# A change to a kernel

A Trainium2 kernel in raw Bass. Each change is traced through the code before it is run; then its result is given, and at the end why.

## The inputs

From the reference program:

~~~python
kernel_name = 'mk_flamingo_gated_d1_seqx_r4_81cfc3'
~~~

The reference program's inputs, by name, type and shape:

~~~text
x: float32 [16, 256, 512]
ctx_2048: float32 [16, 256, 512]
g_xattn: float32 [1]
g_ffn: float32 [1]
L0_xattn_Wi: float32 [1536, 16]
L0_xattn_bi: float32 [16]
L0_xattn_Wf: float32 [1536, 16]
L0_xattn_bf: float32 [16]
L0_xattn_ln_scale: float32 [512]
L0_ffn_input_ids: int32 [4, 256]
L0_ffn_gate_w: float32 [16, 512]
L0_ffn_gate_b: float32 [16]
L0_ffn_W1: float32 [16, 352, 512]
L0_ffn_W3: float32 [16, 352, 512]
L0_ffn_W2: float32 [16, 512, 352]
L0_ffn_Ws1: float32 [352, 512]
L0_ffn_Ws3: float32 [352, 512]
L0_ffn_Ws2: float32 [512, 352]
~~~

## The kernel

This version passes the check below. Parts that the changes do not touch are left out, as marked.

~~~python
from contextlib import ExitStack
import numpy as np
import concourse.bass as bass
from concourse import mybir
F32 = mybir.dt.float32
F32R = mybir.dt.float32r
BF16 = mybir.dt.bfloat16
U32 = mybir.dt.uint32
ACT = mybir.ActivationFunctionType
ALU = mybir.AluOpType
AX = mybir.AxisListType
P = 128
B, S, D = 16, 256, 512
NH, DH = 16, 32
NT = B * S // P
DC = D // P
E, FI, CAP = 16, 352, 256
# ... lines 18 to 20 left out
LN_EPS, CELL_EPS = 1e-5, 1e-6
SCALE = float(DH) ** -0.5
MASKED = -1e30
# ... lines 24 to 26 left out
    def __init__(self, eng, sem):
        self.eng, self.sem, self.n, self.base = eng, sem, 0, 0
    def link(self, ins):
        self.n += 1
        ins.then_inc(self.sem, 1)
        self.eng.wait_ge(self.sem, self.base + self.n)
    def enter(self, i, per):
        self.static = self.n + self.base
        self.base, self.n, self.per = i * per + self.static, 0, per
    def leave(self, rounds):
        assert self.n == self.per, (self.n, self.per)
        self.base, self.n = 0, self.static + self.per * rounds
class Pools:
    def __init__(self, nc, ctx):
        self.nc, self.ctx = nc, ctx
    def sb(self, name, shape, dt=F32):
        return self.ctx.enter_context(self.nc.sbuf_tensor(name, shape, dt))
    def ps(self, name, shape, dt=F32):
        return self.ctx.enter_context(self.nc.psum_tensor(name, shape, dt))
    def sem(self, name):
        return self.ctx.enter_context(self.nc.semaphore(name))
# ... lines 48 to 96 left out
def norm_project_stage(nc, g, d, first):
    tag = "g" if first else "r"
    PAIRS = B // 2
    with ExitStack() as ctx:
# ... lines 101 to 107 left out
        psT = [a.ps(f"{tag}psT{k}", [P, DC, S]) for k in range(2)]
        psG = [a.ps(f"{tag}psG{k}", [P, 512]) for k in range(2)]
        psF = [a.ps(f"{tag}psF{k}", [P, 512]) for k in range(2)]
        chain, var_ready, rs_ready, xn_ready, turned, xt_ready, projected, part_ready, folded, kept = map(
            a.sem, [f"{tag}_{n}" for n in ("chain", "var_ready", "rs_ready", "xn_ready", "turned", "xt_ready",
                                           "projected", "part_ready", "folded", "kept")])
# ... lines 114 to 127 left out
        def run(eng, step, drain, chain=None, per=0):
            for r in range(R0):
                step(0, r, False)
            with eng.Fori(0, LOOPS) as i:
                if chain:
                    chain.enter(i, per)
                for r in range(R0, R0 + 2):
                    step(i, r, False)
                if chain:
                    chain.leave(LOOPS)
            step(LOOPS, R0, True)
            drain(LOOPS, R0)
# ... lines 140 to 181 left out
        def _(dve):
# ... lines 183 to 211 left out
            def step(i, r, is_last):
                if not is_last:
                    measure(i, r + 1)
                norm(i, r)
            run(dve, step, lambda i, r: None, ch, 2 * 3)
        @block.gpsimd
        def _(pool):
            def step(i, r, is_last):
                p, s = 2 * i + r, r % 2
                pool.wait_ge(var_ready, p + 1)
                if r >= 2:
                    pool.wait_ge(xn_ready, p - 1)
                nc.gpsimd.tensor_tensor(g.rs_stage[:, s, :], var[:, s, :], g.neghalf[:, 0:4], ALU.pow).then_inc(rs_ready, 1)
            run(pool, step, lambda i, r: None)
        @block.tensor
        def _(pe):
# ... lines 228 to 269 left out
            def step(i, r, is_last):
                turn(i, r)
                if r >= 1:
                    fold(i, r - 1)
                project(i, r)
            run(pe, step, fold)
        @block.scalar
        def _(act):
# ... lines 278 to 280 left out
            def copy(i, r):
                p = 2 * i + r
                for k in range(2):
# ... lines 284 to 287 left out
                    nc.scalar.activation(xT[k][:, :, :], psT[k][:, :, :], ACT.Copy).then_inc(xt_ready, 1)
                    if first:
                        nc.scalar.activation(g.qT_all[:, bass.ds(n * DC, DC), :], psT[k][:, :, :],
                                             ACT.Copy).then_inc(emptied, 1)
            def sums(i, r):
                p = 2 * i + r
                for k in range(2):
# ... lines 295 to 298 left out
                    nc.scalar.activation(part[k][:, :], psG[k][:, 0:S], ACT.Copy).then_inc(part_ready, 1)
            def keep(i, r):
                p = 2 * i + r
                for k in range(2):
                    n = 2 * p + k
                    act.wait_ge(folded, n + 1)
                    if first:
                        if r >= 1:
                            act.wait_ge(stored[k], 32 * p)
                        out, src = gst[k][:, :], psF[k][0:2 * NH, 0:S]
                    else:
                        out, src = g.logits[:, bass.ds(2 * n, 2), :], psF[k][:, 0:2 * E].rearrange("p (j e) -> p j e", e=E)
                    nc.scalar.activation(out, src, ACT.Copy).then_inc(kept, 1)
# ... lines 312 to 314 left out
            def step(i, r, is_last):
                if first and r >= 1 and not is_last:
                    load_c(2 * i + r + 1, (r + 1) % 2)
                copy(i, r)
                if r >= 1:
                    keep(i, r - 1)
                sums(i, r)
# ... lines 322 to 326 left out
    c.link(nc.vector.scalar_tensor_tensor(out=poly, in0=poly, scalar=0.5, in1=e, op0=ALU.subtract, op1=ALU.mult))
    c.link(nc.vector.scalar_tensor_tensor(out=poly, in0=poly, scalar=1.0, in1=e, op0=ALU.add, op1=ALU.mult))
    c.link(nc.vector.copy_predicated(log_u, mask.bitcast(U32), poly))
def gate_stage(nc, g, d):
    with ExitStack() as ctx:
        a = Pools(nc, ctx)
        e, lu, poly, mask, f = [a.sb("g" + n, [P, 2, S]) for n in ("e", "lu", "poly", "mask", "f")]
        ones = a.sb("gones", [P, S])
        head = a.sb("ghead", [P, 2, 2, S])
        F = a.sb("gF", [P, 2, S])
        am = a.sb("gam", [P, 2, 2, S])
        M = a.sb("gM", [P, 2, S])
        m = a.sb("gm", [P, 2, S])
# ... lines 340 to 346 stand in the diff
        head_in = [a.sem(f"gt_head_in{k}") for k in range(2)]
        block = ctx.enter_context(nc.Block())
        @block.vector
        def _(dve):
            c = Chain(dve, chain)
            nc.vector.memset(ones[:, :], 1.0)
            dve.wait_ge(tanh_ready, 1)
            nc.vector.tensor_scalar(g.coef[:, :], g.coef[:, :], g.tanh[:, 0:1], None, ALU.mult)
            for k in range(2):
                dve.wait_ge(head_in[k], 16)
                last = nc.vector.tensor_scalar(f[:, k, :], head[:, k, 1, :], g.bias[:, 1:2], None, ALU.add)
# ... lines 358 to 364 left out
            for k in range(2):
# ... lines 366 to 371 left out
                nc.vector.sem_inc(exps_go, 1)
                for q in range(3 if k == 1 else 0):
                    src = (am if q == 0 else rest)[:, k, :, :]
# ... lines 375 to 377 left out
            nc.vector.sem_inc(parts_ready, 1)
# ... lines 379 to 382 left out
        def _(act):
            nc.scalar.activation(g.tanh[:, :], g.branch[:, :], ACT.Tanh).then_inc(tanh_ready, 1)
            act.wait_ge(abs_ready, 1)
            nc.scalar.activation(e[:, :, :], poly[:, :, :], ACT.Exp, scale=-1.0).then_inc(e_ready, 1)
            act.wait_ge(e_ready, 1)
            nc.scalar.activation(lu[:, :, :], e[:, :, :], ACT.Ln, bias=1.0).then_inc(e_ready, 1)
            for k in range(2):
                act.wait_ge(exps_go, k + 1)
                nc.scalar.activation(ex[:, k, 0, :], am[:, k, 0, 0:P], ACT.Exp, bias=am[:, k, 1, P - 1:P])
                nc.scalar.activation(ex[:, k, 1, :], am[:, k, 1, P:S], ACT.Exp, bias=M[:, k, P - 1:P])
                nc.scalar.activation(ex[:, k, 2:4, :].rearrange("p a t -> p (a t)"), m[:, k, :], ACT.Exp,
                                     scale=-1.0).then_inc(exps, 1)
                for q in range(3 if k == 0 else 0):
                    if q > 0:
                        act.wait_ge(rest_ready, q)
                    nc.scalar.activation(parts[:, 0, :, q, :], (am if q == 0 else rest)[:, 0, :, :],
                                         ACT.Copy).then_inc(part_made, 1)
        @block.tensor
# ... lines 401 to 408 stand in the diff
            nc.gpsimd.memset(g.aml[:, :, :], 1.0)
            nc.gpsimd.memset(g.amr[:, :, :], 1.0)
            for q in range(2):
                pool.wait_ge(part_made, q + 1)
                nc.gpsimd.tensor_tensor(rest[:, 0, :, :], (am if q == 0 else rest)[:, 0, :, :], parts[:, 0, :, q, :],
                                        ALU.subtract).then_inc(rest_ready, 1)
        @block.sync
        def _(sp):
# ... lines 417 to 463 stand in the diff
            with eng.Fori(0, LOOPS) as i:
                if chain_obj:
                    chain_obj.enter(i, per)
                for r in range(R0, R0 + RPL):
                    step(i, r, False)
                if chain_obj:
# ... lines 470 to 772 stand in the diff
        ab, e, lu, mask, sp, score, sel, tmp, pos = [a.sb("rt_" + n, [P, NT, E]) for n in
                                                     ("ab", "e", "lu", "mask", "sp", "score", "sel", "tmp", "pos")]
        oh = a.sb("rt_oh", [P, 2, NT, E])
        chosen = a.sb("rt_chosen", [P, NT, E], BF16)
# ... lines 777 to 781 left out
        ps_before = a.ps("rt_before", [P, NT, E])
        ps_total = a.ps("rt_total", [P, NT, E])
        chain, abs_ready, e_ready, sp_ready, score_ready, chosen_ready, counted = map(
            a.sem, ["rt_" + n for n in ("chain", "abs", "e_ready", "sp_ready", "score_ready", "chosen_ready", "counted")])
        w_high, gk_ready, pool_chain = a.sem("rt_w_high"), a.sem("rt_gk"), a.sem("rt_pool")
# ... lines 787 to 792 left out
        def _(pool):
# ... lines 794 to 804 left out
            nc.gpsimd.tensor_tensor(gk[:, :, :], picked[:, :, :, 0], picked[:, :, :, 1], ALU.add).then_inc(gk_ready, 1)
        @block.vector
        def _(dve):
# ... lines 808 to 813 left out
            nc.vector.scalar_tensor_tensor(out=sp[:, :, :], in0=l, scalar=0.0, in1=lu[:, :, :], op0=ALU.max,
                                           op1=ALU.add).then_inc(sp_ready, 1)
# ... lines 816 to 829 left out
            nc.vector.tensor_tensor(chosen[:, :, :], oh[:, 0, :, :], oh[:, 1, :, :], ALU.add).then_inc(chosen_ready, 1)
# ... lines 831 to 834 left out
            flat = lambda x: x[:, :, :].rearrange("p e t -> p (e t)")
# ... lines 836 to 872 left out
def load13(sp, g, d, expert, c):
    src = (d.ws13T[c * P:(c + 1) * P, :] if expert is None else
# ... lines 875 to 889 left out
class FfnBuffers:
    def __init__(self, g, a):
# ... lines 892 to 903 left out
        self.psT = a.ps("f_psT", [P, DC, S])
        self.psH = [a.ps(f"f_psH{m}", [P, 2, S]) for m in range(FC)]
        self.psY = [a.ps(f"f_psY{j}", [P, D]) for j in range(2)]
def ffn_part(nc, g, d, b, a, kind, prev):
# ... lines 908 to 917 left out
    w13, w2, xrows, xs, hh, hs, sg, psT, psH, psY = b.w13, b.w2, b.xrows, b.xs, b.hh, b.hs, b.sg, b.psT, b.psH, b.psY
# ... lines 919 to 934 left out
    def run(eng, step, chain=None, per=0):
        for r in range(R0):
            step(0, r, False)
        with eng.Fori(0, LOOPS) as i:
            if chain:
                chain.enter(i, per)
            for r in range(R0, R0 + 2):
                step(i, r, False)
            if chain:
                chain.leave(LOOPS)
        step(LOOPS, R0, True)
# ... lines 946 to 955 left out
    def sync(sp, finish):
# ... lines 957 to 977 left out
        if shared:
            if sending:
                load_weights(sp, g, d, 0)
            if collecting:
# ... lines 982 to 985 left out
                def step(i, r, is_last):
                    q = 2 * i + r
                    if r >= 2:
                        leave(q + (FIRST - 2), 1, 2 * q - 1)
                    leave(q, 0, 2 * q if r >= 2 else q + 1)
# ... lines 991 to 1089 left out
        def step(i, r, is_last):
            hidden(i, r, 0)
            hidden(i, r, 1)
            if not is_last:
                turn(i, r + 1)
            hidden(i, r, 2)
            if r >= 1:
                back(i, r - 1)
# ... lines 1098 to 1133 left out
        def step(i, r, is_last):
            if not shared and r == 0:
                act.wait_ge(prev.s["h_done"], 3 * prev.COUNT)
                split13_high(i, 1)
            silu(i, r, 0)
            silu(i, r, 1)
            high(i, r, 0)
            if sending and is_last:
                part.after.split13_high(0, 0)
            if not is_last:
                split_x(i, r + 1)
            if not shared and r >= 1 and not is_last:
                split13_high(i, r + 1)
            silu(i, r, 2)
            high(i, r, 1)
            high(i, r, 2)
            if not shared or collecting and r == 0 and not is_last:
                split2(i, r)
            if not shared and r >= 1:
                stage(i, r - 1)
        run(act, step)
        return (lambda: None) if shared else (lambda: stage(END[0], END[1] - 1))
    def vector(dve, finish):
# ... lines 1157 to 1192 left out
        def add(i, r):
# ... lines 1194 to 1228 left out
        def step(i, r, is_last):
# ... lines 1230 to 1266 left out
        def drain():
            i, r = END
            q = 2 * i + r
            if shared:
                add(i, r - 1)
            if collecting:
                dve.wait_ge(s["y_taken"], 2 * q)
                collect(q + (FIRST - 2), 1, q - 1)
                collect(q + (FIRST - 1), 0, q + 1)
        run(dve, step, ch if collecting else None, 2 * 2)
        return drain
    def gpsimd(pool, finish):
# ... lines 1279 to 1298 left out
        def gather(k, n):
            pool.wait_ge(s["idx_ready"], n)
            held()
            for e in range(2):
                for j in range(2):
                    nc.gpsimd.indirect_dma_start(
                        out=got[k][:, e, j, :], out_offset=None, in_=d.yexp[:, :],
                        in_offset=bass.IndirectOffsetOnAxis(ap=gidx[k][:, e, j:j + 1], axis=0),
                        bounds_check=last_row, oob_is_err=False).then_inc(got_in[k], 16)
        def step(i, r, is_last):
            q = 2 * i + r
            for m in range(FC):
                if sending and m < 2:
                    scatter(i, r, 2 * m)
                    scatter(i, r, 2 * m + 1)
                rest(i, r, m)
                if collecting and r >= 2 and m == 0:
                    gather(1, 2 * q + 1)
            if collecting:
                gather(0, 2 * q + 2 if r >= 2 else q + 3)
# ... lines 1319 to 1339 left out
        send.after = experts
# ... lines 1341 to 1369 left out
def build(nc, d):
    with ExitStack() as ctx:
        a = Pools(nc, ctx)
        class g:
            xres = a.sb("xres", [P, NT, D])
            ident = a.sb("ident", [P, P])
            identb = a.sb("identb", [P, P], BF16)
            causal = a.sb("causal", [P, 4, P], BF16)
            before = a.sb("before", [P, P], BF16)
            onesb = a.sb("onesb", [P, P], BF16)
            neghalf = a.sb("neghalf", [P, NH])
# ... lines 1381 to 1384 left out
            coef = a.sb("coef", [P, D])
# ... lines 1386 to 1389 left out
            rs_all = a.sb("rs_all", [P, NT])
            idle = a.sb("idle", [P, 2])
            rs_stage = a.sb("rs_stage", [P, 2, 4])
            x_in = [a.sem(f"x_in{k}") for k in range(2)]
# ... lines 1394 to 1400 stand in the diff
                t = Pools(nc, gates)
                g.wg = t.sb("wg", [P, DC, 2 * NH])
                g.wc = t.sb("wc", [P, DC, 2 * NH])
                setup_stage(nc, g, d)
# ... lines 1405 to 1413 left out
        g.w_in = [a.sem(f"w_in{k}") for k in range(DC + 2)]
# ... lines 1415 to 1419 left out
def kernel(**inputs):
# ... lines 1421 to 1428 left out
    arrays = {
# ... lines 1430 to 1433 left out
        "ln_scale": v["L0_xattn_ln_scale"].reshape(1, D),
# ... lines 1435 to 1438 left out
    arrays = {k: _np.ascontiguousarray(a) for k, a in arrays.items()}
    ins = {name: nc.dram_tensor(name, a.shape, _mybir.dt.from_np(a.dtype), kind="ExternalInput").ap()
           for name, a in arrays.items()}
    program(nc, ins)
# ... lines 1443 to 1458 stand in the diff
~~~

## The check

Each version is built for the chip and then run in the instruction-level simulator with its race detector on. The run must end, and the outputs must be finite and agree with the reference within bounds. A version can fail by a data race, a semaphore race, a deadlock, NaN or inf, wrong values, a read of memory that it has not written, or a refusal by the build. The simulator fills memory that was never written with NaN and refuses most reads of bytes that still belong to an earlier tile.

## Change 1, to the kernel above

~~~diff
--- before.py
+++ after.py
@@ -340,7 +340,7 @@
         ex = a.sb("gex", [P, 2, 4, P])
         rest = a.sb("grest", [P, 2, 2, S])
         parts = a.sb("gparts", [P, 2, 2, 3, S], BF16)
-        psE = [a.ps(f"gpsE{k}", [P, 4, P]) for k in range(2)]
+        psE = [a.ps(f"gpsE{k}", [P, 3, P]) for k in range(2)]
         chain, abs_ready, e_ready, exps_go, exps, ex_turned, saved = map(
             a.sem, ["gt_" + n for n in ("chain", "abs", "e", "exps_go", "exps", "ex_turned", "saved")])
         parts_ready, tanh_ready, part_made, rest_ready = map(a.sem, ("gt_parts", "gt_tanh", "gt_part_made", "gt_rest"))
@@ -401,8 +401,8 @@
         def _(pe):
             for k in range(2):
                 pe.wait_ge(exps, k + 1)
-                for q in range(4):
-                    last = nc.tensor.transpose(psE[k][:, q, :], ex[:, k, q, :], g.ident[:, :])
+                for n, q in enumerate((0, 2, 3)):
+                    last = nc.tensor.transpose(psE[k][:, n, :], ex[:, k, q, :], g.ident[:, :])
                 last.then_inc(ex_turned, 1)
         @block.gpsimd
         def _(pool):
@@ -417,47 +417,54 @@
             for k in range(2):
                 sp.dma_start(head[:, k, :, :], d.gt.rearrange("w b h t -> (b h) w t")[k * P:(k + 1) * P]).then_inc(head_in[k], 16)
             for k in range(2):
+                sp.wait_ge(exps, k + 1)
+                sp.dma_start(d.em.rearrange("b h t -> (b h) t")[k * P:(k + 1) * P], ex[:, k, 1, :]).then_inc(saved, 16)
                 if k == 0:
                     sp.wait_ge(part_made, 3)
                 else:
                     sp.wait_ge(parts_ready, 1)
                 for w in range(2):
                     sp.dma_start(d.am[w].rearrange("q b h t -> (b h) q t")[k * P:(k + 1) * P], parts[:, k, w, :, :]).then_inc(saved, 16)
-            sp.wait_ge(saved, 64)
+            sp.wait_ge(saved, 96)
 def attention_stage(nc, g, d):
     with ExitStack() as ctx:
         a = Pools(nc, ctx)
-        ctxs = a.sb("ctxs", [P, 2, D])
-        kT = [a.sb(f"kT{k}", [P, DC, S]) for k in range(2)]
-        vaug = [a.sb(f"vaug{k}", [P, 2, NH, DH + 1]) for k in range(2)]
+        kT = [a.sb(f"kT{u}", [P, DC, S]) for u in range(2)]
+        qst = [a.sb(f"qst{u}", [P, DC, S]) for u in range(2)]
+        ctx0 = a.sb("ctx0", [P, D])
+        emb = a.sb("emb", [P, DC, P])
+        qsc = a.sb("qsc", [P, DC, P])
         kkw = a.sb("kkw", [P, NH, DH])
-        qst = [a.sb(f"qst{k}", [P, DC, S]) for k in range(2)]
+        vaug = [a.sb(f"vaug{u}", [P, 2, NH, DH + 1]) for u in range(2)]
         aml, amr = g.aml, g.amr
-        dec = [a.sb(f"dec{k}", [P, 4, 4, P]) for k in range(2)]
+        dec = [a.sb(f"dec{c}", [P, 4, 4, P]) for c in range(2)]
         state = a.sb("state", [P, DC, 4, DH + 1])
-        num = [a.sb(f"num{k}", [P, NH, DH + 1]) for k in range(2)]
-        cen = [a.sb(f"cen{k}", [P, NH, DH]) for k in range(2)]
-        sm = a.sb("sm", [P, 4, 8, NH])
+        cmat = a.sb("cmat", [P, P])
+        numc = [a.sb(f"numc{c}", [P, NH, DH]) for c in range(2)]
+        sq = a.sb("sq", [P, NH, DH])
+        sm = a.sb("sm", [P, 2, 5, NH])
         psQ = a.ps("psQ", [P, 4, 512])
-        psL = a.ps("psL", [P, 4, P])
-        psT = a.ps("psT", [P, DC, P])
+        ring = [a.ps(f"ring{k}", [P, 512]) for k in range(2)]
         psO = a.ps("psO", [P, 2, 512])
-        outT = a.sb("outT", [P, DC, P])
-        sumT = a.sb("sumT", [P, P])
-        pick = a.sb("pick", [P, DC, 32])
-        (chain, am_done, dec_ready, qk_done, c_done, pv_done, si_done, si_evac, num_ready, cen_ready, sq_ready,
-         ve_ready, hn_ready, x_done, v_ready, kk_ready, qs_ready, pch, ones_set, state_zero, out_copied, back_done,
-         pick_set) = map(
+        (filled, dec_ready, v_ready, s_ready, qk_done, c_done, pv_done, inter_done, sq_ready, o_taken, red_done, ve_ready,
+         t_ready, kk_ready, qsc_ready, ones_set, state_zero, cmat_set, chain, pch) = map(
             a.sem, ["at_" + n for n in (
-                "chain", "am_done", "dec_ready", "qk_done", "c_done", "pv_done", "si_done", "si_evac", "num_ready",
-                "cen_ready", "sq_ready", "ve_ready", "hn_ready", "x_done", "v_ready", "kk_ready", "qs_ready", "pool",
-                "ones_set", "state_zero", "out_copied", "back_done", "pick_set")])
-        ctx_in = a.sem("at_ctx_in")
-        kT_in = [a.sem(f"at_kT_in{k}") for k in range(2)]
-        am_in = [a.sem(f"at_am_in{k}") for k in range(2)]
+                "filled", "dec_ready", "v_ready", "s_ready", "qk_done", "c_done", "pv_done", "inter_done", "sq_ready",
+                "o_taken", "red_done", "ve_ready", "t_ready", "kk_ready", "qsc_ready", "ones_set", "state_zero",
+                "cmat_set", "chain", "pool")])
+        ctx_in, em_in = a.sem("at_ctx_in"), a.sem("at_em_in")
+        kT_in = [a.sem(f"at_kT_in{u}") for u in range(2)]
+        q_in = [a.sem(f"at_q_in{u}") for u in range(2)]
+        am_in = [a.sem(f"at_am_in{c}") for c in range(2)]
         block = ctx.enter_context(nc.Block())
         R0, RPL, LOOPS = 3, 4, 7
         assert R0 + RPL * LOOPS + 1 == NT
+        def first_use(r):
+            return 4 + 22 * (r // 4) + (0, 5, 11, 16)[r % 4]
+        def bank(r, j):
+            return ring[(first_use(r) + j) % 2]
+        def uses(i, r, j):
+            return 22 * i + first_use(r) + j
         def run(eng, chain_obj, per, step, drain):
             for r in range(R0):
                 step(0, r, False)
@@ -470,303 +477,284 @@
                     chain_obj.leave(LOOPS)
             step(LOOPS, R0, True)
             drain(LOOPS, R0)
+        def batch(i, r):
+            return 2 * i + r // 2
         @block.sync
         def _(sp):
-            def load_ctx(b):
-                sp.dma_start(ctxs[:, :, :], d.ctx[bass.ds(b, 1)].rearrange("b (t p) d -> p (b t) d", p=P)).then_inc(ctx_in, 16)
             def load_keys(b, u):
                 sp.dma_start(kT[u][:, :, :], d.ctxT[bass.ds(b, 1)].rearrange("b (c p) t -> p (b c) t", p=P)).then_inc(kT_in[u], 16)
+                sp.dma_start(qst[u][:, :, :], g.qT_all[:, bass.ds(b * DC, DC), :]).then_inc(q_in[u], 16)
+            def load_ctx(b):
+                sp.dma_start(ctx0[:, :], d.ctx[bass.ds(b, 1), 0:P, :].rearrange("b p d -> p (b d)")).then_inc(ctx_in, 16)
+            def load_em(b):
+                for k in range(4):
+                    src = d.em[bass.ds(b, 1)].rearrange("b (g k) t -> k b g t", k=4)[k]
+                    sp.dma_start(emb[32 * k:32 * k + 32, :, :], src.broadcast_to([32, DC, P])).then_inc(em_in, 16)
             def load_decay(b, c):
                 lo = 32 * c
                 sp.dma_start(aml[lo + 3:lo + 6, :, :], d.am[0][:, bass.ds(b, 1), :, c * P:(c + 1) * P].rearrange(
                     "q b h t -> q (b h) t")).then_inc(am_in[c], 16)
                 sp.dma_start(amr[lo:lo + 3, :, :], d.am[1][:, bass.ds(b, 1), :, c * P:(c + 1) * P].rearrange(
                     "q b h t -> q (b h) t")).then_inc(am_in[c], 16)
+            load_keys(0, 0)
             load_decay(0, 0)
-            load_keys(0, 0)
             load_ctx(0)
+            load_em(0)
             load_decay(0, 1)
             def load(b, u, earlier):
-                sp.wait_ge(am_done, 8 * b - 4)
-                load_decay(b, 0)
                 if earlier:
-                    sp.wait_ge(qk_done, 8 * b - 8)
+                    sp.wait_ge(qk_done, 2 * b - 2)
+                    sp.wait_ge(qsc_ready, b - 1)
                 load_keys(b, u)
-                sp.wait_ge(v_ready, b)
                 sp.wait_ge(kk_ready, b)
                 load_ctx(b)
-                sp.wait_ge(am_done, 8 * b)
+                sp.wait_ge(dec_ready, 8 * b - 4)
+                load_decay(b, 0)
+                sp.wait_ge(qsc_ready, b)
+                load_em(b)
+                sp.wait_ge(dec_ready, 8 * b)
                 load_decay(b, 1)
-            load(1, 1, False)
-            with sp.Fori(0, B // 2 - 1) as i:
-                load(2 * i + 2, 0, True)
-                load(2 * i + 3, 1, True)
+            for b in range(1, B):
+                load(b, b % 2, b >= 2)
         @block.tensor
         def _(pe):
-            def scores(i, r, k):
-                n = 4 * i + r
-                u, c = (r // 2) % 2, r % 2
+            def decay(i, r, k, out):
+                c = r % 2
                 if k == 0:
                     pe.wait_ge(am_in[c], 64 * i + 32 * (r // 2 + 1))
-                if 4 * r + k >= 1:
-                    pe.wait_ge(dec_ready, 4 * n + k)
                 for gg in range(4):
                     h = 4 * gg + k
-                    nc.tensor.matmul(psL[:, gg, :], aml[32 * c:32 * c + 6, h, :], amr[32 * c:32 * c + 6, h, :],
+                    nc.tensor.matmul(out[:, gg * P:(gg + 1) * P], aml[32 * c:32 * c + 6, h, :], amr[32 * c:32 * c + 6, h, :],
                                      start=(gg == 0), stop=(gg == 3), skip_group_check=True)
-                nc.tensor.matmul(psL[:, :, :], g.identb[:, :], g.causal[:, :, :], start=False, stop=True,
-                                 skip_group_check=True).then_inc(am_done, 1)
-                if k == 0 and c == 0:
+                nc.tensor.matmul(out[:, :], g.identb[:, :], g.causal[:, :, :].rearrange("p a t -> p (a t)"), start=False,
+                                 stop=True, skip_group_check=True).then_inc(filled, 1)
+            def centre(r, c, out):
+                u = (r // 2) % 2
+                for gg in range(4):
+                    last = nc.tensor.matmul(out[:, gg * P:(gg + 1) * P], kT[u][:, gg, c * P:(c + 1) * P], cmat[:, :],
+                                            start=True, stop=True)
+                last.then_inc(filled, 1)
+            def queries(i, r):
+                n, u, c = 4 * i + r, (r // 2) % 2, r % 2
+                if c == 0:
                     pe.wait_ge(kT_in[u], 16 * i + 16 * (r // 4 + 1))
-                    pe.wait_ge(qs_ready, 2 * i + r // 2 + 1)
+                    pe.wait_ge(q_in[u], 16 * i + 16 * (r // 4 + 1))
                 if r >= 1:
-                    pe.wait_ge(c_done, 4 * n - 3 + k)
+                    pe.wait_ge(c_done, 4 * n)
                 for gg in range(4):
-                    last = nc.tensor.matmul(psQ[:, k, gg * P:(gg + 1) * P], kT[u][32 * k:32 * k + 32, gg, c * P:(c + 1) * P],
-                                            qst[u][32 * k:32 * k + 32, gg, c * P:(c + 1) * P], start=True, stop=True)
+                    for k in range(4):
+                        last = nc.tensor.matmul(psQ[:, k, gg * P:(gg + 1) * P], kT[u][32 * k:32 * k + 32, gg, c * P:(c + 1) * P],
+                                                qst[u][32 * k:32 * k + 32, gg, c * P:(c + 1) * P], start=True, stop=True)
                 last.then_inc(qk_done, 1)
             def values(i, r):
-                n = 4 * i + r
-                u, c = (r // 2) % 2, r % 2
+                n, b, u, c = 4 * i + r, batch(i, r), (r // 2) % 2, r % 2
                 pe.wait_ge(c_done, 4 * n + 4)
                 if r >= 1:
-                    pe.wait_ge(out_copied, n)
+                    pe.wait_ge(o_taken, n)
+                if c == 1:
+                    pe.wait_ge(s_ready, b + 1)
+                    pe.wait_ge(qsc_ready, b + 1)
+                    for gg in range(4):
+                        last = nc.tensor.matmul(psO[:, gg // 2, (gg % 2) * 132:(gg % 2) * 132 + 132], qsc[:, gg, :],
+                                                state[:, gg, :, :].rearrange("p h d -> p (h d)"), start=(gg % 2 == 0),
+                                                stop=False, skip_group_check=True)
+                    last.then_inc(inter_done, 1)
                 for gg in range(4):
                     for k in range(4):
-                        nc.tensor.matmul(psT[32 * k:32 * k + 32, gg, :], vaug[u][:, c, 4 * gg + k, 0:DH],
-                                         dec[c][:, k, gg, :], start=True, stop=True)
-                if r == 0:
-                    pe.wait_ge(pick_set, 1)
-                pe.wait_ge(si_evac, n + 1)
+                        h = 4 * gg + k
+                        at = (h % 8) * (DH + 1)
+                        last = nc.tensor.matmul(psO[:, h // 8, at:at + DH + 1], dec[c][:, k, gg, :], vaug[u][:, c, h, :],
+                                                start=(c == 0 and h % 8 == 0), stop=True, skip_group_check=True)
+                last.then_inc(pv_done, 1)
+            def gather_state(i, r, out):
+                b, u = batch(i, r), (r // 2) % 2
+                pe.wait_ge(kk_ready, b + 1)
                 for gg in range(4):
                     for k in range(4):
-                        last = nc.tensor.matmul(psO[32 * k:32 * k + 32, 1, 0:P], pick[:, gg, :], dec[c][:, k, gg, :],
-                                                start=(gg == 0), stop=(gg == 3), skip_group_check=True)
-                last.then_inc(pv_done, 1)
-            def back(i, r):
-                n = 4 * i + r
-                pe.wait_ge(out_copied, n + 1)
-                for gg in range(4):
-                    nc.tensor.transpose(psO[:, 0, gg * P:(gg + 1) * P], outT[:, gg, :], g.ident[:, :])
-                nc.tensor.transpose(psO[:, 1, P:2 * P], sumT[:, :], g.ident[:, :]).then_inc(back_done, 1)
-            def carry(i, r):
-                n = 4 * i + r
-                u, c = (r // 2) % 2, r % 2
-                if r >= 1:
-                    pe.wait_ge(num_ready, n)
-                if c == 0:
-                    pe.wait_ge(kk_ready, 2 * i + r // 2 + 1)
-                    pe.wait_ge(v_ready, 2 * i + r // 2 + 1)
-                    for gg in range(4):
-                        last = nc.tensor.matmul(psO[:, gg // 2, (gg % 2) * 132:(gg % 2) * 132 + 132],
-                                                kkw[:, 4 * gg:4 * gg + 4, :].rearrange("p h d -> p (h d)"),
-                                                vaug[u][:, 0, 4 * gg:4 * gg + 4, :].rearrange("p h d -> p (h d)"),
-                                                start=True, stop=True)
-                else:
-                    for gg in range(4):
-                        last = nc.tensor.matmul(psO[:, gg // 2, (gg % 2) * 132:(gg % 2) * 132 + 132], qst[u][:, gg, P:S],
-                                                state[:, gg, :, :].rearrange("p h d -> p (h d)"), start=True, stop=True)
-                last.then_inc(si_done, 1)
+                        h = 4 * gg + k
+                        last = nc.tensor.matmul(out[32 * k:32 * k + 32, gg * (DH + 1):(gg + 1) * (DH + 1)], kkw[:, h, :],
+                                                vaug[u][:, 0, h, :], start=True, stop=True)
+                last.then_inc(filled, 1)
             def step(i, r, is_last):
+                n, b, c = 4 * i + r, batch(i, r), r % 2
+                queries(i, r)
+                pe.wait_ge(dec_ready, 4 * n + 1)
+                decay(i, r, 2, bank(r, 0))
+                pe.wait_ge(dec_ready, 4 * n + 2)
+                decay(i, r, 3, bank(r, 1))
                 if r >= 1:
                     values(i, r - 1)
-                scores(i, r, 0)
-                scores(i, r, 1)
-                if r >= 1:
-                    back(i, r - 1)
-                scores(i, r, 2)
-                scores(i, r, 3)
-                carry(i, r)
-            def drain(i, r):
-                values(i, r)
-                back(i, r)
-            run(pe, None, 0, step, drain)
+                if c == 0:
+                    pe.wait_ge(dec_ready, 4 * n + 3)
+                    gather_state(i, r, bank(r, 2))
+                    pe.wait_ge(dec_ready, 4 * n + 4)
+                    decay(i, r + 1, 0, bank(r, 3))
+                    pe.wait_ge(s_ready, b + 1)
+                    decay(i, r + 1, 1, bank(r, 4))
+                elif not is_last:
+                    u = ((r + 1) // 2) % 2
+                    pe.wait_ge(kT_in[u], 16 * i + 16 * ((r + 1) // 4 + 1))
+                    pe.wait_ge(dec_ready, 4 * n + 3)
+                    centre(r + 1, 0, bank(r, 2))
+                    pe.wait_ge(dec_ready, 4 * n + 4)
+                    centre(r + 1, 1, bank(r, 3))
+                    pe.wait_ge(v_ready, 2 * b + 3)
+                    decay(i, r + 1, 0, bank(r, 4))
+                    pe.wait_ge(v_ready, 2 * b + 4)
+                    decay(i, r + 1, 1, bank(r, 5))
+            pe.wait_ge(cmat_set, 1)
+            pe.wait_ge(kT_in[0], 16)
+            centre(0, 0, ring[0])
+            centre(0, 1, ring[1])
+            pe.wait_ge(v_ready, 1)
+            decay(0, 0, 0, ring[0])
+            pe.wait_ge(v_ready, 2)
+            decay(0, 0, 1, ring[1])
+            run(pe, None, 0, step, values)
         @block.scalar
         def _(act):
-            def exps(i, r, k):
-                n = 4 * i + r
-                c = r % 2
-                act.wait_ge(am_done, 4 * n + k + 1)
-                if r >= 2 and k == 0:
-                    act.wait_ge(pv_done, n - 1)
-                nc.scalar.activation(dec[c][:, k, :, :], psL[:, :, :], ACT.Exp).then_inc(dec_ready, 1)
-            def copy_out(i, r):
+            def exps(i, r, k, use, src):
+                act.wait_ge(filled, use + 1)
+                nc.scalar.activation(dec[r % 2][:, k, :, :].rearrange("p a t -> p (a t)"), src[:, :],
+                                     ACT.Exp).then_inc(dec_ready, 1)
+            def keep_values(r, c, use, src):
+                u = (r // 2) % 2
+                act.wait_ge(filled, use + 1)
+                nc.scalar.activation(vaug[u][:, c, :, 0:DH], src[:, :].rearrange("p (h d) -> p h d", d=DH),
+                                     ACT.Copy).then_inc(v_ready, 1)
+            def keep_state(use, src):
+                act.wait_ge(filled, use + 1)
+                for k in range(4):
+                    last = nc.scalar.activation(state[32 * k:32 * k + 32, :, k, :],
+                                                src[32 * k:32 * k + 32, 0:DC * (DH + 1)].rearrange("p (g e) -> p g e", e=DH + 1),
+                                                ACT.Copy, scale=SCALE)
+                last.then_inc(s_ready, 1)
+            def square(i, r):
                 n = 4 * i + r
                 act.wait_ge(pv_done, n + 1)
                 if r >= 1:
-                    act.wait_ge(back_done, n)
-                nc.scalar.activation(sumT[:, :], psO[:, 1, 0:P], ACT.Copy)
-                nc.scalar.activation(outT[:, :, :], psT[:, :, :], ACT.Copy).then_inc(out_copied, 1)
-            def values(i, r):
-                n, b, u = 4 * i + r, 2 * i + r // 2, (r // 2) % 2
-                if r >= 4:
-                    act.wait_ge(pv_done, n - 2)
-                    act.wait_ge(si_done, n - 2)
-                nc.scalar.activation(qst[u][:, :, :], g.qT_all[:, bass.ds(b * DC, DC), :], ACT.Copy).then_inc(qs_ready, 1)
-                act.wait_ge(ctx_in, 32 * i + 16 * (r // 2 + 1))
-                nc.scalar.activation(vaug[u][:, :, :, 0:DH], ctxs[:, :, :].rearrange("p t (h d) -> p t h d", d=DH),
-                                     ACT.Copy).then_inc(v_ready, 1)
-            def square(i, r):
-                n = 4 * i + r
-                act.wait_ge(cen_ready, n + 1)
-                nc.scalar.activation(num[r % 2][:, :, 0:DH], cen[r % 2][:, :, :], ACT.Square).then_inc(sq_ready, 1)
+                    act.wait_ge(red_done, n)
+                o = psO[:, :, 0:264].rearrange("p a (h e) -> p a h e", e=DH + 1)[:, :, :, 0:DH]
+                nc.scalar.activation(sq[:, :, :].rearrange("p (a h) d -> p a h d", a=2), o, ACT.Square).then_inc(sq_ready, 1)
+            def step(i, r, is_last):
+                use = lambda j: uses(i, r, j)
+                exps(i, r, 2, use(0), bank(r, 0))
+                exps(i, r, 3, use(1), bank(r, 1))
+                if r >= 1:
+                    square(i, r - 1)
+                if r % 2 == 0:
+                    keep_state(use(2), bank(r, 2))
+                    exps(i, r + 1, 0, use(3), bank(r, 3))
+                    exps(i, r + 1, 1, use(4), bank(r, 4))
+                elif not is_last:
+                    keep_values(r + 1, 0, use(2), bank(r, 2))
+                    keep_values(r + 1, 1, use(3), bank(r, 3))
+                    exps(i, r + 1, 0, use(4), bank(r, 4))
+                    exps(i, r + 1, 1, use(5), bank(r, 5))
             act.wait_ge(ones_set, 1)
-            values(0, 0)
-            def step(i, r, is_last):
-                exps(i, r, 0)
-                if r >= 1:
-                    copy_out(i, r - 1)
-                exps(i, r, 1)
-                if r >= 2:
-                    square(i, r - 2)
-                exps(i, r, 2)
-                exps(i, r, 3)
-                if r % 2 == 1 and not is_last:
-                    values(i, r + 1)
-            def drain(i, r):
-                copy_out(i, r)
-                square(i, r - 1)
-                square(i, r)
-            run(act, None, 0, step, drain)
+            act.wait_ge(state_zero, 1)
+            keep_values(0, 0, 0, ring[0])
+            keep_values(0, 1, 1, ring[1])
+            exps(0, 0, 0, 2, ring[0])
+            exps(0, 0, 1, 3, ring[1])
+            run(act, None, 0, step, square)
         @block.vector
         def _(dve):
             c_ = Chain(dve, chain)
+            def tm(kind, i, r):
+                return g.tmE[:, kind, bass.ds(batch(i, r) * NH, NH)].rearrange("p (a h) -> p a h", a=2)
             def weigh(i, r, k):
-                n = 4 * i + r
-                c = r % 2
+                n, c = 4 * i + r, r % 2
                 dve.wait_ge(dec_ready, 4 * n + k + 1)
-                dve.wait_ge(qk_done, 4 * n + k + 1)
+                if k == 0:
+                    dve.wait_ge(qk_done, n + 1)
                 dk = dec[c][:, k, :, :].rearrange("p a t -> p (a t)")
                 nc.vector.scalar_tensor_tensor(out=dk, in0=psQ[:, k, :], scalar=SCALE, in1=dk,
                                                op0=ALU.mult, op1=ALU.mult).then_inc(c_done, 1)
-            def gather(i, r):
-                n = 4 * i + r
-                c = r % 2
-                dve.wait_ge(back_done, n + 1)
-                o = psO[:, 0, :].rearrange("p (h e) -> p h e", e=DH)
-                total = psO[:, 1, P:2 * P].rearrange("p (k x) -> p x k", x=32)[:, 0:4, :]
-                to, tt = num[c][:, :, 0:DH], num[c][:, :, DH].rearrange("p (x k) -> p x k", k=4)
-                if c == 0:
-                    nc.vector.tensor_copy(to, o)
-                    c_.link(nc.vector.tensor_copy(tt, total))
-                else:
-                    nc.vector.tensor_tensor(to, to, o, ALU.add)
-                    c_.link(nc.vector.tensor_tensor(tt, tt, total, ALU.add))
-                nc.vector.sem_inc(num_ready, 1)
-            def carry(i, r):
-                n = 4 * i + r
-                c = r % 2
-                dve.wait_ge(si_done, n + 1)
-                if c == 0:
-                    for k in range(4):
-                        src = psO[32 * k:32 * k + 32, :, 0:264].rearrange("p a (g h e) -> p a g h e", g=2, e=33)[:, :, :, k, :]
-                        dst = state[32 * k:32 * k + 32, :, k, :].rearrange("p (a g) e -> p a g e", a=2)
-                        last = nc.vector.tensor_scalar(dst, src, SCALE, None, ALU.mult)
-                    last.then_inc(si_evac, 1)
-                else:
-                    o = psO[:, :, 0:264].rearrange("p a (h e) -> p a h e", e=33)
-                    em = tm(1, i, r).rearrange("p (a h o) -> p a h o", a=2, o=1).broadcast_to([P, 2, 8, 33])
-                    nc.vector.tensor_tensor(num[1][:, :, :].rearrange("p (a h) e -> p a h e", a=2), o, em,
-                                            ALU.mult).then_inc(si_evac, 1)
-            def tm(kind, i, r):
-                return g.tmE[:, kind, bass.ds((2 * i + r // 2) * NH, NH)]
-            def centre(i, r):
-                n = 4 * i + r
-                c, q = r % 2, r % 4
-                v = sm[:, q]
-                total = num[c][:, :, DH]
-                nc.vector.tensor_reduce(v[:, 0, :], num[c][:, :, 0:DH], AX.X, ALU.add)
-                c_.link(nc.vector.scalar_tensor_tensor(out=v[:, 2, :], in0=total, scalar=-1.0, in1=total,
+            def take(i, r):
+                n, c = 4 * i + r, r % 2
+                v = sm[:, r % 2]
+                dve.wait_ge(sq_ready, n + 1)
+                o = psO[:, :, 0:264].rearrange("p a (h e) -> p a h e", e=DH + 1)
+                total = o[:, :, :, DH]
+                half = lambda k: v[:, k, :].rearrange("p (a h) -> p a h", a=2)
+                nc.vector.tensor_tensor(numc[c][:, :, :].rearrange("p (a h) d -> p a h d", a=2), o[:, :, :, 0:DH],
+                                        g.coef[:, :].rearrange("p (a h d) -> p a h d", a=2, d=DH), ALU.mult)
+                c_.link(nc.vector.scalar_tensor_tensor(out=half(0), in0=total, scalar=-1.0, in1=tm(1 + c, i, r),
                                                        op0=ALU.mult, op1=ALU.max))
-                nc.vector.tensor_scalar(v[:, 1, :], v[:, 0, :], 1.0 / DH, None, ALU.mult)
-                c_.link(nc.vector.tensor_tensor(v[:, 2, :], v[:, 2, :], tm(2 + c, i, r), ALU.max))
-                nc.vector.tensor_tensor(cen[c][:, :, :], num[c][:, :, 0:DH],
-                                        v[:, 1, :].rearrange("p (h o) -> p h o", o=1).broadcast_to([P, NH, DH]),
-                                        ALU.subtract).then_inc(cen_ready, 1)
-                c_.link(nc.vector.tensor_scalar(v[:, 2, :], v[:, 2, :], CELL_EPS, None, ALU.add))
-                c_.link(nc.vector.reciprocal(v[:, 3, :], v[:, 2, :]))
-                c_.link(nc.vector.tensor_tensor(v[:, 4, :], v[:, 3, :], v[:, 3, :], ALU.mult))
-            def spread(i, r):
-                n = 4 * i + r
-                v = sm[:, r % 4]
-                dve.wait_ge(sq_ready, n + 1)
-                c_.link(nc.vector.tensor_reduce(v[:, 5, :], num[r % 2][:, :, 0:DH], AX.X, ALU.add))
-                c_.link(nc.vector.scalar_tensor_tensor(out=v[:, 5, :], in0=v[:, 5, :], scalar=1.0 / DH, in1=v[:, 4, :],
-                                                       op0=ALU.mult, op1=ALU.mult))
-                nc.vector.tensor_scalar(v[:, 5, :], v[:, 5, :], CELL_EPS, None, ALU.add).then_inc(ve_ready, 1)
+                c_.link(nc.vector.tensor_tensor(half(1), total, half(0), ALU.max))
+                nc.vector.sem_inc(o_taken, 1)
+                c_.link(nc.vector.tensor_scalar(v[:, 1, :], v[:, 1, :], CELL_EPS, None, ALU.add))
+                nc.vector.scalar_tensor_tensor(out=v[:, 2, :], in0=v[:, 1, :], scalar=CELL_EPS, in1=v[:, 1, :],
+                                               op0=ALU.mult, op1=ALU.mult)
+                c_.link(nc.vector.tensor_reduce(v[:, 3, :], sq[:, :, :], AX.X, ALU.add))
+                nc.vector.sem_inc(red_done, 1)
+                nc.vector.scalar_tensor_tensor(out=v[:, 4, :], in0=v[:, 3, :], scalar=1.0 / DH, in1=v[:, 2, :],
+                                               op0=ALU.mult, op1=ALU.add).then_inc(ve_ready, 1)
             def residual(i, r):
                 n = 4 * i + r
-                dve.wait_ge(hn_ready, n + 1)
+                dve.wait_ge(t_ready, n + 1)
                 x = g.xres[:, bass.ds(n, 1), :].rearrange("p a d -> p (a d)")
-                nc.vector.tensor_tensor(x, x, cen[r % 2][:, :, :].rearrange("p h d -> p (h d)"), ALU.add).then_inc(x_done, 1)
+                nc.vector.tensor_tensor(x, x, numc[r % 2][:, :, :].rearrange("p h d -> p (h d)"), ALU.add)
             nc.vector.memset(state[:, :, :, :], 0.0).then_inc(state_zero, 1)
-            dve.wait_ge(state_zero, 1)
             def step(i, r, is_last):
+                for k in range(4):
+                    weigh(i, r, k)
+                if r >= 2:
+                    residual(i, r - 2)
                 if r >= 1:
-                    carry(i, r - 1)
-                if r >= 2:
-                    centre(i, r - 2)
-                weigh(i, r, 0)
-                if r >= 3:
-                    residual(i, r - 3)
-                weigh(i, r, 1)
-                if r >= 1:
-                    gather(i, r - 1)
-                if r >= 2:
-                    spread(i, r - 2)
-                weigh(i, r, 2)
-                weigh(i, r, 3)
+                    take(i, r - 1)
             def drain(i, r):
-                carry(i, r)
-                centre(i, r - 1)
-                gather(i, r)
-                spread(i, r - 1)
-                residual(i, r - 2)
-                centre(i, r)
-                spread(i, r)
                 residual(i, r - 1)
+                take(i, r)
                 residual(i, r)
-            run(dve, c_, 4 * 8, step, drain)
+            run(dve, c_, 4 * 4, step, drain)
         @block.gpsimd
         def _(pool):
             c_ = Chain(pool, pch)
-            for k in range(2):
-                last = nc.gpsimd.memset(vaug[k][:, :, :, DH:DH + 1], 1.0)
+            for u in range(2):
+                last = nc.gpsimd.memset(vaug[u][:, :, :, DH:DH + 1], 1.0)
             last.then_inc(ones_set, 1)
-            c_.link(nc.gpsimd.memset(pick[:, :, :], 0.0))
-            for q in range(DC):
-                last = nc.gpsimd.memset(pick[:, q, q:q + 1], 1.0)
-            last.then_inc(pick_set, 1)
+            c_.link(nc.gpsimd.memset(cmat[:, :], -1.0 / DH))
+            blocks = cmat[:, :].rearrange("p (k e) -> p k e", e=DH)
+            c_.link(nc.gpsimd.affine_select(out=blocks, in_=blocks, compare_op=ALU.is_ge, fill=0.0, base=0,
+                                            pattern=[[-DH, 4], [0, DH]], channel_multiplier=1))
+            c_.link(nc.gpsimd.affine_select(out=blocks, in_=blocks, compare_op=ALU.is_ge, fill=0.0, base=DH - 1,
+                                            pattern=[[DH, 4], [0, DH]], channel_multiplier=-1))
+            nc.gpsimd.affine_select(out=cmat[:, :], in_=cmat[:, :], compare_op=ALU.not_equal, fill=1.0 - 1.0 / DH,
+                                    base=0, pattern=[[-1, P]], channel_multiplier=1).then_inc(cmat_set, 1)
             def keys(i, r):
-                n, b = 4 * i + r, 2 * i + r // 2
+                b = batch(i, r)
                 pool.wait_ge(ctx_in, 32 * i + 16 * (r // 2 + 1))
                 if r >= 2:
-                    pool.wait_ge(si_done, n - 1)
+                    pool.wait_ge(s_ready, b)
                 kw = g.tmE[:, 0, bass.ds(b * NH, NH)].rearrange("p (h o) -> p h o", o=1).broadcast_to([P, NH, DH])
-                nc.gpsimd.tensor_tensor(kkw[:, :, :], ctxs[:, 0, :].rearrange("p (h d) -> p h d", d=DH), kw,
+                nc.gpsimd.tensor_tensor(kkw[:, :, :], ctx0[:, :].rearrange("p (h d) -> p h d", d=DH), kw,
                                         ALU.mult).then_inc(kk_ready, 1)
+            def scale_queries(i, r):
+                b, u = batch(i, r), (r // 2) % 2
+                pool.wait_ge(q_in[u], 16 * i + 16 * (r // 4 + 1))
+                pool.wait_ge(em_in, 128 * i + 64 * (r // 2 + 1))
+                if r >= 2:
+                    pool.wait_ge(inter_done, b)
+                nc.gpsimd.tensor_tensor(qsc[:, :, :], qst[u][:, :, P:S], emb[:, :, :], ALU.mult).then_inc(qsc_ready, 1)
             def normalise(i, r):
                 n = 4 * i + r
-                q = r % 4
-                v = sm[:, q]
+                v = sm[:, r % 2]
                 pool.wait_ge(ve_ready, n + 1)
-                c_.link(nc.gpsimd.tensor_tensor(v[:, 6, :], v[:, 5, :], g.neghalf[:, 0:NH], ALU.pow))
-                c_.link(nc.gpsimd.tensor_tensor(v[:, 7, :], v[:, 6, :], v[:, 3, :], ALU.mult))
-                c_.link(nc.gpsimd.tensor_tensor(cen[r % 2][:, :, :], cen[r % 2][:, :, :],
-                                                v[:, 7, :].rearrange("p (h o) -> p h o", o=1).broadcast_to([P, NH, DH]),
-                                                ALU.mult))
-                flat = cen[r % 2][:, :, :].rearrange("p h d -> p (h d)")
-                nc.gpsimd.tensor_tensor(flat, flat, g.coef[:, :], ALU.mult).then_inc(hn_ready, 1)
+                c_.link(nc.gpsimd.tensor_tensor(v[:, 4, :], v[:, 4, :], g.neghalf[:, 0:NH], ALU.pow))
+                nc.gpsimd.tensor_tensor(numc[r % 2][:, :, :], numc[r % 2][:, :, :],
+                                        v[:, 4, :].rearrange("p (h o) -> p h o", o=1).broadcast_to([P, NH, DH]),
+                                        ALU.mult).then_inc(t_ready, 1)
             keys(0, 0)
             def step(i, r, is_last):
-                if r >= 2:
-                    normalise(i, r - 2)
+                if r % 2 == 0:
+                    scale_queries(i, r)
+                if r >= 1:
+                    normalise(i, r - 1)
                 if r % 2 == 1 and not is_last:
                     keys(i, r + 1)
-            def drain(i, r):
-                normalise(i, r - 1)
-                normalise(i, r)
-            run(pool, c_, 4 * 4 - 4, step, drain)
+            run(pool, c_, 4, step, normalise)
 def routing_stage(nc, g, d):
     with ExitStack() as ctx:
         a = Pools(nc, ctx)
@@ -1394,7 +1382,7 @@
         with ExitStack() as cell:
             c = Pools(nc, cell)
             g.qT_all = c.sb("qT_all", [P, B * DC, S])
-            g.tmE = c.sb("tmE", [P, 4, B * NH])
+            g.tmE = c.sb("tmE", [P, 3, B * NH])
             g.aml = c.sb("aml", [38, NH, P], BF16)
             g.amr = c.sb("amr", [38, NH, P], BF16)
             with ExitStack() as gates:
@@ -1443,16 +1431,17 @@
     r = _run(nc, [arrays], core_ids=[0])
     return r.results[0]["out"]
 class Dram:
-    def __init__(self, ins, out, gt, am, disp, yexp):
+    def __init__(self, ins, out, gt, am, em, disp, yexp):
         self.x, self.ctx, self.ctxT = ins["x"], ins["ctx"], ins["ctxT"]
         self.g_xattn, self.g_ffn, self.wgate, self.gbias = ins["g_xattn"], ins["g_ffn"], ins["wgate"], ins["gbias"]
         self.ln_scale, self.gate_wT, self.gate_b = ins["ln_scale"], ins["gate_wT"], ins["gate_b"]
         self.w13T, self.w2T, self.ws13T, self.ws2T = ins["w13T"], ins["w2T"], ins["ws13T"], ins["ws2T"]
-        self.out, self.gt, self.am, self.disp, self.yexp = out, gt, am, disp, yexp
+        self.out, self.gt, self.am, self.em, self.disp, self.yexp = out, gt, am, em, disp, yexp
 def program(nc, ins):
     out = nc.dram_tensor("out", (B, S, D), F32, kind="ExternalOutput").ap()
     gt = nc.dram_tensor("gates", (2, B, NH, S), F32, kind="Internal").ap()
     am = nc.dram_tensor("am", (2, 3, B, NH, S), BF16, kind="Internal").ap()
+    em = nc.dram_tensor("em", (B, NH, P), F32, kind="Internal").ap()
     disp = nc.dram_tensor("disp", (E * CAP, D), F32, kind="Internal").ap()
     yexp = nc.dram_tensor("yexp", (E * CAP, D), F32, kind="Internal").ap()
-    build(nc, Dram(ins, out, gt, am, disp, yexp))
+    build(nc, Dram(ins, out, gt, am, em, disp, yexp))
~~~

### Trace

1. Hunks in order.
 - `psE` goes from `[P, 4, P]` to `[P, 3, P]`.
 - The gate PE transposes `ex` kinds 0, 2, 3 only.
 - The gate SP stores `ex[:, k, 1, :]` to DRAM `em`; the `saved` target goes from 64 to 96.
 - Attention buffers, PSUM (`psQ`, `ring`, `psO`) and semaphores are redone.
 - All five attention engine programs are rewritten, with a two-bank ring for decay, centred values and state.
 - `tmE` drops to 3 kinds; `Dram` and `program` gain `em`.

2. Gate stage. Is 96 right? Each k gives one `em` store and two `am` stores, so 2·3·16 = 96. The `ex[:, k, 1, :]` write precedes the activation that increments `exps`, and ScalarE's queue is strict FIFO; SP waits `exps >= k + 1`. `em` is complete before the block ends. The copy from `psE` to `tmE` stands in left-out lines (379-382 or near). The new kinds are 0 = key weight, 1 and 2 = the two floors, which match `tm(1 + c, i, r)` and `g.tmE[:, 0, ...]` in `keys`.

3. PSUM and SBUF. `psQ` takes 4 banks, `ring` 2, `psO` 2: 8 of 8. SBUF shrinks: `ctxs`, `num`, `outT`, `sumT`, `pick` go (with `sm` smaller), while `emb`, `qsc`, `ctx0`, `cmat`, `sq` come in at about 8.5 KiB against about 14 KiB removed or saved. No space problem.

4. Ring numbering. Even chunks use 5 slots and odd chunks 6: offsets 0, 5, 11, 16 and period 22, which is even, so bank parity holds across iterations. The prologue makes uses 0 to 3, and `first_use(0)` = 4. For i=0, r=3: 20; r=4: 26. For the last, i=7, r=3: 154+20 = 174. ACT consumes in the same order with `filled >= use + 1`.

5. Does PE ever overwrite an unread ring bank? Use j must follow the reader of use j−2.
 - Chunk n: slot 0 follows `decay` k=0 of n, wait `4n+1`; slot 1 follows k=1, `4n+2`.
 - Even n: gather follows slot 0, `4n+3`; slot 3 follows slot 1, `4n+4`; slot 4 follows the gather, `s_ready b+1`.
 - Odd n: the two centres wait `4n+3` and `4n+4`; the next decays wait `v_ready 2b+3` and `2b+4`. The prologue's `v_ready` reaches 2, so batch b+1's first copy is count 2b+3. Each wait names the exact reader.

6. `dec` reuse. `exps(r+1, 0)` writes `dec[(r+1)%2]`, last read by `values(r-1)`. In ACT step r, `square(r-1)` comes first and waits `pv_done >= n`, which is that very `values`. For r=0, `exps(0, 1, 0)` writes `dec[1]` for the first time. Closed.

7. `psO`. `values(n)` waits `o_taken >= n`, the take of n−1, whose `sem_inc` follows links placed after all `psO` reads; `take` itself waited `sq_ready`, so ACT has finished too. Written bits: for c=0, `start` is true at h=0 and h=8, clearing each bank, and the later heads overwrite. For c=1 the inter matmuls start at gg=0 and gg=2, overwrite the rest, and the pv matmuls, all `start=False`, add on set bits. This is the first idiom of the Trainium skill's PSUM page: one `first_mm` per bank, disjoint columns. Columns agree: head 4gg+k sits at (gg%2)·132 + 33k both ways.

8. `psQ` and row tiles. `queries` puts each 32-row tile k in its own bank `psQ[:, k]`, so different row tiles do not share a bank. `gather_state` uses K=128 with column tiles at partitions 32k; every matmul there is its own start and stop on fresh columns, so clearing bits loses no sum. `queries` waits `c_done >= 4n`; `weigh` waits `qk_done >= n+1`.

9. State, `kkw`, `vaug`. `keep_state(b)` overwrites `state` read by the inter matmuls of b−1. Those are in `values(r-1)`, issued before `gather_state`, and the skill's TensorE page says MATMULs complete in program order; `filled` of the gather therefore covers them. Zero blocks come from the DVE memset, awaited by `state_zero`. `keys` waits `s_ready >= b` before rewriting `kkw`. `keep_values` for b+1 rewrites the `vaug` of b−1, whose last `values` ran by PE step 2b, covered by ACT's `pv_done` wait. The ones column is awaited by `ones_set`.

10. SP loads. Batch b reuses `kT`/`qst` of b−2: `qk_done >= 2b-2` covers chunks 2b−4 and 2b−3, and `qsc_ready >= b-1` covers Pool's read; the centre matmuls came earlier on PE. `ctx0` waits `kk_ready >= b`; `emb` waits `qsc_ready >= b`; the decay rows wait `8b-4` and `8b`, the last exps of chunks 2b−2 and 2b−1. Counts: `em_in` 64 per batch, `128i + 64(r//2+1)`; `am_in` 32; `kT_in`, `q_in` 16 per use. No two generations are in flight on one semaphore.

11. Can this cycle? At PE step 2b−1 `centre` needs load_keys(b), which needs Pool step 2b−4 and queries 2b−3. Its decay needs `kk_ready b` (Pool step 2b−3) and `dec_ready 8b-4` (ACT step 2b−2). At step 2b `gather_state` needs `keys(b)` from Pool step 2b−1, which follows `normalise(2b-2)`, then `take(2b-2)` in DVE step 2b−1, then `values(2b-2)` early in PE step 2b−1. Chunk 1's decay at step 2b needs `qsc_ready b`, hence `inter_done b-1`, made at PE step 2b−2. All point backward. For the end, n=31 skips the next-chunk branch; drains run `values`, `square`, `take`, `normalise`, `residual` of 31. No cycle.

12. Chains. DVE: `take` has 4 links, one take per step, 4·4 per iteration. Pool: 3 setup links plus one per `normalise`, per = 4. The asserts hold.

13. DVE/Pool hazards. `take(r-1)` rewrites the `sm` and `numc` slots of r−3; `residual(r-2)` just waited `t_ready`, past `normalise(r-3)`, and `residual(r-3)` was a step earlier, ahead of the links of `take(r-2)`, whose waits cover it. Is v[2] read too soon? It is written without a link, but the linked `tensor_reduce` follows it, so the skill's "one intervening DVE op" and the semaphore both lie between. `take` has one PSUM tensor input per instruction; Pool touches SBUF only.

14. Arithmetic. `cmat` is −1/32 in each 32-block, with 1−1/32 on the diagonal: the selects keep p−32k ≥ 0 and 31−p+32k ≥ 0. Centring values centres the numerator. num·(ss/DH + eps·den²)^−½ equals the old normalised value; den is max(|total|, floor) + eps, positive. `coef` now multiplies before the norm factor, but `sq` is taken from unscaled `psO`. `emb[32k+d, g, t]` carries head 4g+k, as `qst` does.

15. No fault found. The riskiest access is the two-bank ring, closed by the waits of step 5; the remaining doubt is the unprinted `psE`-to-`tmE` copy. The forecast is a pass.

Verdict before the run: it passes the check (chance of passing: 82 in 100).

### Result

The version passed the check. It also gave the right result on a Trainium2 chip.

## Why change 1 passed

A near version failed with a data race:

~~~text
PsumBankConflict: PSUM bank conflict (core 0): Activation READ(psO) and the earlier DVE READ(psO) both use PSUM bank 6, partitions 0-31, and nothing orders them: the earlier instruction is DVE instruction #169 and engine Activation is only synchronized with DVE instructions through #163.
[cut]
~~~

From that version to this one:

~~~diff
--- before.py
+++ after.py
@@ -551,5 +551,4 @@
                 pe.wait_ge(c_done, 4 * n + 4)
                 if r >= 1:
-                    pe.wait_ge(sq_ready, n)
                     pe.wait_ge(o_taken, n)
                 if c == 1:
@@ -676,5 +675,5 @@
                 n, c = 4 * i + r, r % 2
                 v = sm[:, r % 2]
-                dve.wait_ge(pv_done, n + 1)
+                dve.wait_ge(sq_ready, n + 1)
                 o = psO[:, :, 0:264].rearrange("p a (h e) -> p a h e", e=DH + 1)
                 total = o[:, :, :, DH]
@@ -689,5 +688,4 @@
                 nc.vector.scalar_tensor_tensor(out=v[:, 2, :], in0=v[:, 1, :], scalar=CELL_EPS, in1=v[:, 1, :],
                                                op0=ALU.mult, op1=ALU.mult)
-                dve.wait_ge(sq_ready, n + 1)
                 c_.link(nc.vector.tensor_reduce(v[:, 3, :], sq[:, :, :], AX.X, ALU.add))
                 nc.vector.sem_inc(red_done, 1)
@@ -703,11 +701,11 @@
                 for k in range(4):
                     weigh(i, r, k)
+                if r >= 2:
+                    residual(i, r - 2)
                 if r >= 1:
                     take(i, r - 1)
-                if r >= 2:
-                    residual(i, r - 2)
             def drain(i, r):
+                residual(i, r - 1)
                 take(i, r)
-                residual(i, r - 1)
                 residual(i, r)
             run(dve, c_, 4 * 4, step, drain)
~~~

The most delicate place is `psO`, which ScalarE and VectorE both read. `square` passes the numerators through `ACT.Square`, and `take` reads the same columns for `numc`, and column `DH` of each head for `total`. With `psQ` on four banks and `ring` on two, `psO` holds banks 6 and 7.

In the near version `take` began with `dve.wait_ge(pv_done, n + 1)`, the same event that releases `square`. Its `sq_ready` wait came only before the `tensor_reduce` of `sq`, after the `psO` reads. Nothing ordered the two readers; the message names exactly this pair, on bank 6, partitions 0-31. The Trainium skill's PSUM page gives the same rule: two engines must not touch one bank and quadrant at once, reads against reads included.

Here `take` starts with `dve.wait_ge(sq_ready, n + 1)`, so it follows the square of chunk n. The next square waits `pv_done` for chunk n+1, and the `values` behind that waits `o_taken`, which `take` raises after its `psO` reads. The readers therefore alternate. The same start makes the PE's own `sq_ready` wait redundant, since `o_taken` now implies it. The run on a chip also gave the right result.

The trace in hindsight. The forecast was right. Step 7 holds the deciding line: "`take` itself waited `sq_ready`, so ACT has finished too". It used that only to free `psO` for the next matmuls, not to keep the ACT and DVE reads apart, and step 15 named the ring as the riskiest access.

Step 3 is loose in "about 14 KiB removed or saved": `ctxs` 4096, `num` 4224, `outT` 2048, `sumT` 512, `pick` 512 and the `sm` saving 1408 total 12,800 bytes, 12.5 KiB; the smaller `tmE`, which step 3 does not list, saves 1 KiB more, 13.5 KiB in all. The conclusion stands.

Step 2 left the copy from `psE` to `tmE` to unprinted lines and so did the doubt in step 15; the passing result settles it.

To carry over. When ScalarE and VectorE both read one PSUM tile released by the same matmul semaphore, check that one reader waits for the other, and that the next round's reader waits through the refill for the second.
